# A change to a kernel

A Trainium2 kernel in raw Bass. Each change is traced through the code before it is run; then its result is given, and at the end why.

## The inputs

From the reference program:

~~~python
kernel_name = 'mk_flamingo_gated_d4_seqx_r4_61c94e'
~~~

The reference program's inputs, by name, type and shape:

~~~text
x: float32 [2, 1024, 256]
ctx_1024: float32 [2, 154, 256]
mask_BxS2_bk0: bool [2, 154]
g_xattn: float32 [4]
g_ffn: float32 [4]
L0_xattn_w_q: float32 [256, 256]
L0_xattn_w_k: float32 [256, 256]
L0_xattn_w_v: float32 [256, 256]
L0_ffn_Wr: float32 [256, 8]
L0_ffn_W1: float32 [8, 256, 1024]
L0_ffn_b1: float32 [8, 1024]
L0_ffn_W2: float32 [8, 1024, 256]
L0_ffn_b2: float32 [8, 256]
L1_xattn_ln_x_g: float32 [256]
L1_xattn_ln_x_b: float32 [256]
L1_xattn_ln_l_g: float32 [256]
L1_xattn_ln_l_b: float32 [256]
L1_xattn_q_gamma: float32 [64]
L1_xattn_k_gamma: float32 [64]
L1_xattn_W_q: float32 [256, 256]
L1_xattn_W_kv: float32 [256, 512]
L1_xattn_W_out: float32 [256, 256]
L1_xattn_b_out: float32 [256]
L1_ffn_W1: float32 [8, 256, 512]
L1_ffn_b1: float32 [8, 512]
L1_ffn_W3: float32 [8, 256, 512]
L1_ffn_b3: float32 [8, 512]
L1_ffn_W2: float32 [8, 512, 256]
L1_ffn_b2: float32 [8, 256]
L1_ffn_Wg: float32 [256, 8]
L1_ffn_bg: float32 [8]
L1_ffn_Wf: float32 [256, 256]
L1_ffn_bf: float32 [256]
L2_xattn_w_sim: float32 [768]
L2_xattn_b_sim: float32 [1]
L2_xattn_W_qv: float32 [1024, 256]
L2_xattn_b_qv: float32 [256]
L2_ffn_gate_w: float32 [8, 256]
L2_ffn_gate_b: float32 [8]
L2_ffn_rms_w: float32 [8]
L2_ffn_w1: float32 [8, 256, 512]
L2_ffn_b1: float32 [8, 512]
L2_ffn_w2: float32 [8, 512, 256]
L2_ffn_b2: float32 [8, 256]
L3_xattn_ln_g: float32 [256]
L3_xattn_ln_b: float32 [256]
L3_xattn_Wq: float32 [256, 1024]
L3_xattn_Wkv: float32 [256, 2048]
L3_xattn_Wm: float32 [256, 1024]
L3_xattn_Wo: float32 [1024, 256]
L3_xattn_bo: float32 [256]
L3_ffn_wg: float32 [32, 256]
L3_ffn_w1: float32 [32, 256, 256]
L3_ffn_w2: float32 [32, 256, 256]
L3_ffn_w3: float32 [32, 256, 256]
L3_ffn_sw1: float32 [256, 256]
L3_ffn_sw2: float32 [256, 256]
L3_ffn_sw3: float32 [256, 256]
~~~

## The kernel

This version passes the check below. Parts that the changes do not touch are left out, as marked.

~~~python
from contextlib import ExitStack, contextmanager
import concourse.bass as bass
from concourse import mybir
F32 = mybir.dt.float32
F32R = mybir.dt.float32r
I32 = mybir.dt.int32
U32 = mybir.dt.uint32
ALU = mybir.AluOpType
ACT = mybir.ActivationFunctionType
AX = mybir.AxisListType
P = 128
BATCH, SEQ, D = 2, 1024, 256
# ... lines 13 to 16 left out
CTX = 154
CTX_FIRST = 78
CHUNKS = ((0, CTX_FIRST), (CTX_FIRST, CTX - CTX_FIRST))
EPS = 1e-5
TURN_BANKS = 4
class Steps:
    def __init__(self, engine, sem, first=0):
        self.engine, self.sem, self.first, self.n = engine, sem, first, 0
# ... lines 25 to 27 left out
    def wait(self):
        self.n += 1
        self.engine.wait_ge(self.sem, self.first + self.n)
def tile_of(tensor, t):
    return tensor[:, bass.ds(t, 1), :].rearrange("p a d -> p (a d)")
def expert(weights, e):
    return weights[bass.ds(e, 1), :, :].rearrange("a r c -> (a r) c")
def column(tensor, c):
    return tensor[:, bass.ds(c, 1)]
ROOT_STEPS = 12
NORM_STEPS = TILES + 6 + ROOT_STEPS
def inverse_root(dve, step, out, value, scale, eps, scratch):
    v, half = scratch
    step(dve.tensor_scalar(v, value, scale, eps, ALU.mult, ALU.add))
    step(dve.tensor_scalar(half.bitcast(I32), v.bitcast(I32), 1, None, ALU.logical_shift_right))
    step(dve.tensor_scalar(out.bitcast(I32), half.bitcast(I32), -1.0, float(0x5F3759DF), ALU.mult, ALU.add))
# ... lines 44 to 47 left out
def row_statistics(dve, chip, sem, first, source, twice=False):
    with dve.Fori(0, TILES // 4) as i:
        for u in range(4):
            dve.bn_stats(tile_of(chip.stats, i * 4 + u), tile_of(source, i * 4 + u)).then_inc(sem, 1)
    dve.wait_ge(sem, first + TILES)
    aggregate(dve, sem, first + TILES, chip.stats[:], chip.mean[:], chip.inv_std[:],
              (chip.small_a[:], chip.small_b[:], chip.small_c[:]), twice)
AGGREGATE_STEPS = 6 + ROOT_STEPS
def aggregate(dve, sem, first, stats, mean, inv_std, small, twice=False):
# ... lines 57 to 61 left out
    dve.wait_ge(sem, first + 3)
    step = Steps(dve, sem, first + 3)
# ... lines 64 to 96 left out
    def sb(name, shape, dtype=F32):
        return stack.enter_context(nc.sbuf_tensor(f"{stage}_{name}", shape, dtype))
# ... lines 99 to 101 left out
    def sem(name):
        semaphores.append(nc.alloc_semaphore(name=f"{stage}_{name}"))
        return semaphores[-1]
# ... lines 105 to 113 left out
        sb, _, _ = scope(nc, stack, "chip", clear=False)
# ... lines 115 to 125 left out
        self.before = sb("before", [P, P])
# ... lines 127 to 133 left out
        sb, psum, sem = scope(nc, stack, "setup")
# ... lines 135 to 177 left out
def l0_attention(nc, chip, I):
    with ExitStack() as stack:
        sb, psum, sem = scope(nc, stack, "l0a")
# ... lines 181 to 199 left out
        def steps(engine, run):
            with engine.Fori(0, BATCH_TILES - 1) as i:
# ... lines 202 to 282 left out
        def _(dve):
# ... lines 284 to 290 left out
            def normalize(i):
                for u in range(BATCH):
                    t = i + u * BATCH_TILES
                    dve.tensor_scalar(chip.stage[:, u, :], tile_of(chip.x, t), column(chip.mean, t),
                                      column(chip.inv_std, t), ALU.subtract, ALU.mult).then_inc(staged, 1)
# ... lines 296 to 339 left out
def expert_bases(dve, step, ones, rank, upto, compare, thresholds, tiles, ends, tile_counts):
    experts = tiles.shape[1]
    step(dve.tensor_tensor(compare, spread(upto[:, :, TILES - 1], TILES), thresholds, ALU.is_gt))
    step(dve.tensor_reduce(tiles, compare, AX.X, ALU.add))
    step(dve.tensor_scalar(tiles, tiles, 1.0, None, ALU.max))
    step(dve.tensor_copy(tile_counts, tiles))
    step(dve.tensor_tensor_scan(ends, ones[:, 0:experts], tiles, 0.0, ALU.mult, ALU.add))
    step(dve.tensor_tensor(ends, ends, tiles, ALU.subtract))
    step(dve.scalar_tensor_tensor(rank, spread(ends, TILES), float(P), rank, ALU.mult, ALU.add))
def routing_constants(pool, sem, order, restart, thresholds, ascending):
    experts = order.shape[2]
    step = 1 if ascending else -1
# ... lines 352 to 359 left out
def tiles_of_expert(engine, tile_counts, e, g, max_tiles):
    n = engine.value_load(tile_counts[0:1, bass.ds(e, 1)], min_val=1, max_val=TILES)
    with engine.Fori(0, n):
        yield engine.snap(g, min_val=1, max_val=max_tiles)
        engine.reg_add(g, g, 1)
def one_register(engine, name):
    g = engine.alloc_register(name)
    engine.reg_mov(g, 1)
    return g
# ... lines 369 to 374 left out
def show_slots(dve, step, sem, place, slot, lane, column, lanes, columns, ids, at_column, of_token, at_lane):
# ... lines 376 to 378 left out
    step(dve.tensor_scalar(column, slot, 7, None, ALU.logical_shift_right))
    step(dve.tensor_tensor(at_column, spread(column, width), columns.unsqueeze(1).to_broadcast([P, entries, width]), ALU.is_equal))
# ... lines 381 to 391 left out
def token_table(dve, step, sums, own, spare, table):
    step(dve.scalar_tensor_tensor(spare, sums, 0.0, own.to_broadcast([P, sums.shape[1]]), ALU.is_equal, ALU.mult))
    step(dve.scalar_tensor_tensor(table, sums, float(TOKENS), spare, ALU.add, ALU.add))
ROUTE_BEHIND = 3
def turn_raw_and_route(pe, chip, s, psum, p_logits, p_sums, w, experts, loaded, routed, summed):
    for n in range(TILES + ROUTE_BEHIND):
# ... lines 398 to 403 left out
        if n == ROUTE_BEHIND:
# ... lines 405 to 407 left out
            ins.then_inc(summed, 1)
# ... lines 409 to 422 left out
def l0_ffn(nc, chip, I):
    E, F = 8, 1024
# ... lines 425 to 427 left out
    MAX_TILES = TILES + E - 1
    SLOT_TILES = MAX_TILES + 3
    rows = nc.dram_tensor("l0f_rows", [TOKENS + P, D], F32, kind="Internal").ap()
    sums = nc.dram_tensor("l0f_sums", [TOKENS + P, D], F32, kind="Internal").ap()
    with ExitStack() as stack:
        sb, psum, sem = scope(nc, stack, "l0f")
# ... lines 434 to 438 left out
        logits, exps, chosen, product = (sb(n, [P, TILES, E]) for n in ("logits", "exps", "chosen", "product"))
        order, offset = sb("order", [P, TILES, E]), sb("offset", [P, TILES, E])
# ... lines 441 to 454 stand in the diff
        p_xt = psum("p_xt", [P, 512])
        p_hidden = psum("p_hidden", [P, HB, 512])
        p_y = psum("p_y", [P, 512])
        turn = TurnSemaphores(sem, "t")
        (loaded, b_loaded, b2_loaded, zeroed, rows_kept, constants, norm_steps, b1_turned, b1_kept, routed, exped, chose, ranked, route_steps,
         lanes_shown, inverted, tabled, placed, x_loaded, x_turned, x_kept, h_done, h_kept, y_done, y_kept, y_stored, added, y_free, passed) = (sem(n) for n in (
# ... lines 461 to 467 stand in the diff
        def load_expert(engine, e, u):
            engine.dma_start(w1[:, u, :, :], expert(I["L0_ffn_W1"], e).rearrange("(c p) f -> p c f", p=P)).then_inc(w_loaded[u], 16)
            engine.dma_start(w2[:, u, :, :], expert(I["L0_ffn_W2"], e).rearrange("(c p) d -> p c d", p=P)).then_inc(w_loaded[u], 16)
        @block.sync
        def _(sp):
# ... lines 473 to 483 left out
            sp.wait_ge(all_stored, 1)
            for q in range(4):
                sp.dma_start(fetched[:, 4 * q:4 * (q + 1), :], sums[4 * q * P:4 * (q + 1) * P, :].rearrange("(t p) d -> p t d", p=P)
# ... lines 487 to 518 stand in the diff
            turn_raw_and_route(pe, chip, turn, p_hidden, p_route[:, 0:TILES * E], p_y[:, 448:448 + E], wr, E, (loaded, 16), routed, summed)
            pe.wait_ge(route_steps, 1)
            pe.wait_ge(b_loaded, 16)
            pe.transpose(p_y[:, 0:E * FC], b1_rows[:], chip.ident[0:E * FC, 0:E * FC]).then_inc(b1_turned, 1)
            pe.wait_ge(chose, 1)
            rank_pe(pe, chip, chosen[:], p_route[:, 128:256].rearrange("p (e t) -> p e t", e=E),
                    p_route[:, 256:384].rearrange("p (e t) -> p e t", e=E)).then_inc(ranked, 1)
# ... lines 526 to 537 stand in the diff
                for u in range(2):
                    pe.wait_ge(w_loaded[u], i * 32 + 32)
                    pe.sem_inc(passed, 1)
                    with tiles_of_expert(pe, tile_counts, i * 2 + u, g, MAX_TILES) as at:
                        pe.wait_ge(x_kept, at)
                        for f in range(FC):
                            for c in range(DC):
# ... lines 545 to 551 stand in the diff
                            ins = pe.matmul(p_y[:, 0:D], hidden[:, f, :], w2[:, u, f, :], start=f == 0, stop=f == FC - 1)
                        ins.then_inc(y_done, 1)
        @block.scalar
        def _(act):
# ... lines 556 to 561 left out
            g = one_register(act, "l0f_act_g")
            def run_expert(e, u, reload):
                with tiles_of_expert(act, tile_counts, e, g, MAX_TILES) as at:
                    act.wait_ge(y_done, at)
                    for f in range(FC):
                        act.wait_ge(h_done, at * FC + (f // CB + 1) * CB)
                        act.activation(hidden[:, f, :], p_hidden[:, f // CB, (f % CB) * P:(f % CB + 1) * P], ACT.Gelu,
                                       bias=column(b1, e * FC + f)).then_inc(h_kept, 1)
                if reload:
                    done = act.snap(g, min_val=1, max_val=MAX_TILES + 1)
                    act.wait_ge(y_done, done)
                    load_expert(act, e + 2, u)
            with act.Fori(0, E // 2 - 1) as i:
# ... lines 575 to 579 left out
        def _(dve):
            row_statistics(dve, chip, norm_steps, 0, chip.x)
            step = Steps(dve, route_steps)
            dve.wait_ge(summed, 1)
# ... lines 584 to 598 left out
            dve.wait_ge(b1_turned, 1)
            dve.tensor_copy(b1[:], p_y[:, 0:E * FC]).then_inc(b1_kept, 1)
            dve.wait_ge(ranked, 1)
# ... lines 602 to 608 stand in the diff
            dve.wait_ge(inverted, 1)
            token_table(dve, step, p_route[:, 384:384 + SLOT_TILES], own[:], spare[:], table[:])
            dve.sem_inc(tabled, 1)
            dve.sem_inc(placed, 1)
            dve.wait_ge(b2_loaded, 16)
            dve.sem_inc(y_kept, 1)
# ... lines 615 to 621 stand in the diff
                with tiles_of_expert(dve, tile_counts, e, g, MAX_TILES) as at:
# ... lines 623 to 629 stand in the diff
                    dve.wait_ge(fetched_part[t // 4], 16)
                dve.scalar_tensor_tensor(chip.x[:, t, :], fetched[:, t, :], weight[:, t:t + 1], chip.x[:, t, :],
                                         ALU.mult, ALU.add).then_inc(added, 1)
def l1_ffn(nc, chip, I):
    E, F, K = 8, 512, 2
    FC = F // P
    MAX_TILES = K * TILES + E - 1
    SLOT_TILES = MAX_TILES + 3
    ENTRIES = K * TILES
    rows = nc.dram_tensor("l1f_rows", [TOKENS + P, D], F32, kind="Internal").ap()
    outs = nc.dram_tensor("l1f_outs", [K * TOKENS + P, D], F32, kind="Internal").ap()
    with ExitStack() as stack:
        sb, psum, sem = scope(nc, stack, "l1f")
# ... lines 643 to 649 left out
        order = sb("order", [P, TILES, E])
        offset = sb("offset", [P, TILES, E])
        restart, thresholds, rank, upto, compare = (sb(n, [P, E, TILES]) for n in ("restart", "thresholds", "rank", "upto", "compare"))
# ... lines 653 to 659 stand in the diff
        at_lane = sb("at_lane", [P, ENTRIES, P], F32R)
# ... lines 661 to 667 stand in the diff
        mixed, mixed_t = sb("mixed", [P, 4, D]), sb("mixed_t", [P, 4, D])
        p_route = psum("p_route", [P, 512])
        p_xt = psum("p_xt", [P, 512])
# ... lines 671 to 673 left out
        (loaded, b_loaded, b2_loaded, zeroed, rows_kept, constants, norm_steps, b_turned, b_kept, routed, exped, chose,
         ranked, route_steps, lanes_shown, inverted, placed, x_loaded, x_turned, x_kept, h_done, h3_kept, h13_kept,
         h_kept, y_done, y_kept, y_stored, all_stored, y_free, passed, mix_steps, mixed_turned, mixed_kept, out_done,
         added, biased) = (sem(n) for n in (
            "loaded", "b_loaded", "b2_loaded", "zeroed", "rows_kept", "constants", "norm_steps", "b_turned", "b_kept",
            "routed", "exped", "chose", "ranked", "route_steps", "lanes_shown", "inverted", "placed", "x_loaded",
# ... lines 680 to 686 stand in the diff
            engine.dma_start(w1[:, u, :, :], expert(I["L1_ffn_W1"], e).rearrange("(c p) f -> p c f", p=P)).then_inc(w_loaded[u], 16)
            engine.dma_start(w3[:, u, :, :], expert(I["L1_ffn_W3"], e).rearrange("(c p) f -> p c f", p=P)).then_inc(w_loaded[u], 16)
            engine.dma_start(w2[:, u, :, :], expert(I["L1_ffn_W2"], e).rearrange("(c p) d -> p c d", p=P)).then_inc(w_loaded[u], 16)
# ... lines 690 to 694 left out
        def _(sp):
# ... lines 696 to 709 left out
            load_expert(sp, 1, 1)
            sp.wait_ge(all_stored, 1)
            for q in range(4):
# ... lines 713 to 746 stand in the diff
            turn_raw_and_route(pe, chip, turn, p_h, p_route[:, 0:TILES * E], p_y[:, 448:448 + E], wg, E, (loaded, 32), routed, summed)
            pe.wait_ge(route_steps, 1)
            pe.wait_ge(b_loaded, 32)
            pe.transpose(p_y[:, 0:2 * E * FC], b13_rows[:], chip.ident[0:2 * E * FC, 0:2 * E * FC]).then_inc(b_turned, 1)
            pe.wait_ge(chose, 1)
            rank_pe(pe, chip, chosen[:], p_route[:, 128:256].rearrange("p (e t) -> p e t", e=E),
                    p_route[:, 256:384].rearrange("p (e t) -> p e t", e=E)).then_inc(ranked, 1)
# ... lines 754 to 765 stand in the diff
                for u in range(2):
                    pe.wait_ge(w_loaded[u], i * 48 + 48)
                    pe.sem_inc(passed, 1)
                    with tiles_of_expert(pe, tile_counts, i * 2 + u, g, MAX_TILES) as at:
# ... lines 770 to 772 left out
                        for half in range(2):
                            for bank, w in ((2 + half, w3), (half, w1)):
                                for f in (2 * half, 2 * half + 1):
                                    for c in range(DC):
# ... lines 777 to 783 stand in the diff
                            ins = pe.matmul(p_y[:, 0:D], hidden[:, f, :], w2[:, u, f, :], start=f == 0, stop=f == FC - 1)
                        ins.then_inc(y_done, 1)
# ... lines 786 to 804 left out
        def _(act):
# ... lines 806 to 811 left out
            g = one_register(act, "l1f_act_g")
            def run_expert(e, u, reload):
                with tiles_of_expert(act, tile_counts, e, g, MAX_TILES) as at:
                    act.wait_ge(y_done, at)
                    for first, end in ((0, 2), (2, 3), (3, 4)):
                        act.wait_ge(h13_kept, at * 4 + end)
                        act.activation(hidden[:, first:end, :], h13[:, first:end, :], ACT.Silu).then_inc(h_kept, 1)
                if reload:
                    done = act.snap(g, min_val=1, max_val=MAX_TILES + 1)
                    act.wait_ge(y_done, done)
                    load_expert(act, e + 2, u)
            with act.Fori(0, E // 2 - 1) as i:
# ... lines 824 to 827 left out
            act.wait_ge(all_stored, 1)
# ... lines 829 to 836 left out
        def _(dve):
            row_statistics(dve, chip, norm_steps, 0, chip.x)
            step = Steps(dve, route_steps)
            dve.wait_ge(summed, 1)
# ... lines 841 to 859 left out
            dve.tensor_copy(b13[:], p_y[:, 0:2 * E * FC]).then_inc(b_kept, 1)
            dve.wait_ge(ranked, 1)
# ... lines 862 to 868 stand in the diff
            show_slots(dve, step, lanes_shown, place[:], slot[:], lane[:], column_of[:], lanes[:], columns[:], ids[:], at_column[:], of_token[:], at_lane[:])
            dve.wait_ge(inverted, 1)
# ... lines 871 to 873 left out
            step(dve.scalar_tensor_tensor(in_table[:], padding[:], float(TOKENS), distance[:], ALU.add, ALU.subtract))
            dve.sem_inc(placed, 1)
# ... lines 876 to 881 stand in the diff
            dve.sem_inc(h13_kept, 4)
            step(dve.tensor_scalar(gbf[:], gbf[:], chip.gates[:, 5:6], None, ALU.mult))
# ... lines 884 to 890 stand in the diff
                                  ).then_inc(biased, 1)
            g = one_register(dve, "l1f_dve_g")
            with dve.Fori(0, E) as e:
                with tiles_of_expert(dve, tile_counts, e, g, MAX_TILES) as at:
                    dve.wait_ge(h_kept, at * 3)
                    for half in range(2):
                        dve.wait_ge(h_done, at * 4 + (2 * half + 1))
                        for f in (2 * half, 2 * half + 1):
                            dve.tensor_scalar(h3[:, f, :], p_h[:, 2 + half, (f % 2) * P:(f % 2 + 1) * P],
                                              column(b13, e * FC + (E * FC + f)), None, ALU.add).then_inc(h3_kept, 1)
                        dve.wait_ge(h_done, at * 4 + (2 * half + 2))
                        for f in (2 * half, 2 * half + 1):
                            dve.wait_ge(h3_kept, at * 4 + (f + 1))
                            dve.scalar_tensor_tensor(h13[:, f, :], p_h[:, half, (f % 2) * P:(f % 2 + 1) * P],
                                                     column(b13, e * FC + f), h3[:, f, :], ALU.add, ALU.mult).then_inc(h13_kept, 1)
# ... lines 906 to 912 stand in the diff
                dve.wait_ge(out_done, t + 1)
                dve.scalar_tensor_tensor(chip.x[:, t, :], p_h[:, 2 + t % 2, 0:D], chip.gates[:, 5:6], chip.x[:, t, :],
# ... lines 915 to 930 left out
        sb, psum, sem = scope(nc, stack, "l2a")
# ... lines 932 to 1185 left out
def l2_ffn(nc, chip, I):
    E, F = 8, 512
# ... lines 1188 to 1190 left out
    with ExitStack() as stack:
        sb, psum, sem = scope(nc, stack, "l2f")
# ... lines 1193 to 1216 left out
        def pairs(engine, run):
            with engine.Fori(0, E // 2 - 1) as i:
# ... lines 1219 to 1221 left out
        def _(sp):
# ... lines 1223 to 1229 left out
            with sp.Fori(1, E // 2) as i:
# ... lines 1231 to 1234 left out
        def _(pool):
            with pool.Fori(0, E // 2) as i:
# ... lines 1237 to 1242 left out
        def _(pe):
# ... lines 1244 to 1257 left out
            def run(i, more):
                first = more
                def make_hidden(n):
# ... lines 1261 to 1264 left out
                    if first:
# ... lines 1266 to 1296 left out
        def _(act):
# ... lines 1298 to 1304 left out
            with act.Fori(0, E // 2) as i:
                act.wait_ge(h_kept, i * (2 * BLOCKS * FC) + FC)
                act.copy(b1_pair[:], b1[:, bass.ds(i * (2 * FC), 2 * FC)]).then_inc(pair_kept, 1)
                act.wait_ge(pair_kept, i + 1)
                for n in range(2 * BLOCKS):
                    at = i * (2 * BLOCKS) + n
                    act.wait_ge(y_done, i * (4 * BLOCKS) + max(2 * (n - 1), 0) + (1 + 4 * BLOCKS))
                    for f in range(FC):
                        bias = column(b1_pair, (n // BLOCKS) * FC + f)
# ... lines 1314 to 1320 left out
        def _(dve):
# ... lines 1322 to 1381 left out
            with dve.Fori(0, TILES // 4) as i:
                for u in range(4):
                    t = i * 4 + u
                    dve.scalar_tensor_tensor(tile_of(chip.x, t), tile_of(y, t), column(weight, t), tile_of(chip.x, t),
# ... lines 1386 to 1400 left out
    row, rows = CHUNKS[c - BATCH_TILES]
# ... lines 1402 to 1412 left out
class Uses:
    def __init__(self, names, done, read, maxima):
        self.names, self.done, self.read, self.maxima = names, done, read, maxima
    def bank(self, name):
        return self.names.index(name) % 2
    def done_with(self, name):
        return self.done + (self.names.index(name) + 1)
# ... lines 1420 to 1423 left out
class Attention:
    def __init__(self, sb, psum, sem, projected, gate, split=False, out_t=None):
# ... lines 1426 to 1466 left out
    def uses_before(self, unit):
        first, each = len(self.first_order), len(self.order)
        return unit * each + first, unit * (each // 2) + first // 2
    def cycle(self, unit):
        done, read = self.uses_before(unit)
        return Uses(self.order, done, read, unit * 16 + 16)
    def last(self, unit):
        done, read = self.uses_before(unit)
        return Uses(list(FIRST_OUT + LAST_OUT + OWN_FIRST), done, read, 0)
    def epilogue(self, unit):
        done, read = self.uses_before(unit)
        return Uses(list(OWN_LAST), done + 12, read + 6, 0)
# ... lines 1479 to 1539 left out
        at, end = c * BLOCK, min((c + 1) * BLOCK, KEYS)
# ... lines 1541 to 1548 left out
    at = {}
# ... lines 1550 to 1553 left out
        at[name] = 14 + 2 * j
    at["nA"], at["nB"] = 24, 38
    for j, name in enumerate(LAST_OUT):
        at[name] = 28 + 2 * j
    for j, name in enumerate(OWN_FIRST):
        at[name] = 36 + j
# ... lines 1560 to 1563 left out
    before = uses.read
# ... lines 1565 to 1570 left out
        row, rows = key_chunk(c)
# ... lines 1572 to 1585 left out
        row, rows = key_chunk(c)
# ... lines 1587 to 1600 left out
    for at in range(0, SLOTS_OF_UNIT, a.slots_together):
# ... lines 1602 to 1618 left out
        row, rows = key_chunk(c)
# ... lines 1620 to 1794 left out
def attention_units(engine, pairs, cycle):
    units = BATCH * pairs
    cycle(0, 0, True)
    if pairs > 2:
        with engine.Fori(0, pairs - 2) as i:
# ... lines 1800 to 1811 left out
def l1_attention(nc, chip, I):
    PAIRS = 2
    INNER = 2 * HEAD * PAIRS
# ... lines 1815 to 1818 left out
    with ExitStack() as kept_stack:
        sb, _, sem = scope(nc, kept_stack, "l1a")
# ... lines 1821 to 1828 left out
        with ExitStack() as stack:
# ... lines 1830 to 1875 left out
            def _(pe):
# ... lines 1877 to 1899 left out
                def project_tile(n):
# ... lines 1901 to 1905 left out
                    if t < TILES:
                        source, at, first = chip.xt, t * P, 0
                    else:
                        source, at, first = ctxn_t, (t - TILES) // 2 * CTX + CHUNKS[t % 2][0], INNER
                    for c in range(DC):
                        pe.matmul(pq[0:rows, bank, first:2 * INNER], source[:, c, at:at + rows], w[:, c, first:2 * INNER],
# ... lines 1912 to 1932 left out
            def _(act):
# ... lines 1934 to 1949 left out
                def keep_tile(n):
                    t, bank = in_order[n], n % 2
                    rows, first = tile_rows(t), 0 if t < TILES else INNER
                    act.wait_ge(projected, n + 1)
                    act.copy(qk[0:rows, t, first:2 * INNER], pq[0:rows, bank, first:2 * INNER]).then_inc(qk_kept, 1)
                    if n >= 2:
                        act.wait_ge(reduced, n - 1)
                    act.activation(squares[0:rows, bank, first:2 * INNER], pq[0:rows, bank, first:2 * INNER], ACT.Square).then_inc(squared, 1)
# ... lines 1958 to 1978 left out
            def _(dve):
# ... lines 1980 to 1997 left out
                def add_squares(n):
                    t = in_order[n]
                    rows, first = tile_rows(t), 0 if t < TILES else INNER
                    dve.wait_ge(squared, n + 1)
                    dve.tensor_reduce(sums[0:rows, n, first // HEAD:2 * HEADS],
                                      squares[0:rows, n % 2, first:2 * INNER].rearrange("p (h d) -> p h d", d=HEAD), AX.X, ALU.add
# ... lines 2004 to 2010 left out
                def scale_tile(n):
                    t = in_order[n]
                    rows, first = tile_rows(t), 0 if t < TILES else INNER
                    dve.wait_ge(qk_kept, n + 1)
                    part = qk[0:rows, t, first:2 * INNER].rearrange("p (h d) -> p h d", d=HEAD)
                    dve.tensor_tensor(part, part, spread(inv[0:rows, n, first // HEAD:2 * HEADS], HEAD), ALU.mult).then_inc(scaled, 1)
# ... lines 2017 to 2109 left out
def l3_attention(nc, chip, I):
    PAIRS = 8
    INNER = 2 * HEAD * PAIRS
    SCALE = HEAD ** -0.5
    with ExitStack() as stack:
        sb, psum, sem = scope(nc, stack, "l3a")
# ... lines 2116 to 2124 left out
        def load_weights(sp, pair):
            for k, (name, at) in enumerate((("L3_xattn_Wq", 0), ("L3_xattn_Wkv", 0), ("L3_xattn_Wkv", INNER), ("L3_xattn_Wm", 0))):
                sp.dma_start(w[:, k, :, :], I[name].rearrange("(c p) n -> p c n", p=P)[:, :, bass.ds(pair * P + at, P)]).then_inc(w_loaded, 16)
        def load_w_out(sp, pair):
            sp.dma_start(wo[:], I["L3_xattn_Wo"][bass.ds(pair * P, P), :]).then_inc(wo_loaded, 16)
        def project_pe(pe, bank, name, unit, u):
            if name == "q0" and u == 0:
                first = isinstance(unit, int) and unit == 0
                pe.wait_ge(w_loaded, 64 if first else unit * 32 + 96)
# ... lines 2134 to 2159 left out
        def _(sp):
# ... lines 2161 to 2179 left out
            with sp.Fori(0, PAIRS - 2) as i:
# ... lines 2181 to 2237 left out
def l3_ffn(nc, chip, I, out):
    E, F, K = 32, 256, 4
# ... lines 2240 to 2250 left out
    with ExitStack() as stack:
        sb, psum, sem = scope(nc, stack, "l3f")
# ... lines 2253 to 2265 left out
        scatter_index = sb("scatter_index", [P, K, TILES], I32)
        token_index, row_weight = sb("token_index", [P, 2, 3], I32), sb("row_weight", [P, 2, 3])
# ... lines 2268 to 2272 left out
        (loaded, s_loaded, zeroed, cleared, constants, norm_steps, wg_turned, wg_kept, routed, exped, chose, ranked, route_steps,
         placed, scattered, z_done, z_silu_kept, z_kept, z_out, z_added, x_turned, xt_kept, h_done, silu_kept, h_kept, y_done,
         y_kept, y_free, summed, based, copied, meta_kept, weighed, probs_kept, taken) = (sem(n) for n in (
            "loaded", "s_loaded", "zeroed", "cleared", "constants", "norm_steps", "wg_turned", "wg_kept", "routed", "exped", "chose",
            "ranked", "route_steps", "placed", "scattered", "z_done", "z_silu_kept", "z_kept", "z_out", "z_added", "x_turned",
            "xt_kept", "h_done", "silu_kept", "h_kept", "y_done", "y_kept", "y_free", "summed", "based", "copied", "meta_kept",
            "weighed", "probs_kept", "taken"))
        w_loaded = [sem("w_loaded0"), sem("w_loaded1")]
        x_loaded = [sem("x_loaded0"), sem("x_loaded1")]
# ... lines 2282 to 2285 left out
        def slot_rows(slots, rows, e, u):
            last, n = PIECES[2]
            return ((slots[bass.ds(e * CAP, 2 * P), :].rearrange("(t p) d -> p t d", p=P), rows[:, u, 0:2, :]),
                    (slots[bass.ds(e * CAP + last, n), :], rows[0:n, u, 2, :]))
        def load_rows(sp, e, u):
            for dram, rows in slot_rows(slots_x, x_rows, e, u):
                sp.dma_start(rows, dram).then_inc(x_loaded[u], 16)
        def experts(engine, run):
            with engine.Fori(0, E // 2 - 1) as i:
# ... lines 2295 to 2299 left out
        def _(sp):
# ... lines 2301 to 2316 left out
            def run(e, u, i, more):
                if more:
                    sp.wait_ge(x_turned, e + 1)
# ... lines 2320 to 2324 left out
            sp.wait_ge(summed, 48 * E)
# ... lines 2326 to 2329 left out
        def _(pool):
            pool.sem_inc(y_free, 2)
# ... lines 2332 to 2350 left out
            for k in range(K):
                pool.wait_ge(placed, k + 1)
                for t in range(TILES):
                    pool.indirect_dma_start(slots_x, bass.IndirectOffsetOnAxis(scatter_index[:, k, t:t + 1], 0), x_ext[:, t, :], None
                                            ).then_inc(scattered, 16)
            pool.wait_ge(based, 32)
            def run(e, u, i, more):
                pool.wait_ge(meta_kept, e + 1)
                pool.wait_ge(y_kept, e * 3 + 4)
                pool.sem_inc(taken, 1)
                for j, (at, n) in enumerate(PIECES):
                    pool.indirect_dma_start(sums, bass.IndirectOffsetOnAxis(token_index[0:n, u, j:j + 1], 0), y_rows[0:n, u, j, :], None,
                                            compute_op=ALU.add).then_inc(summed, 16)
                pool.wait_ge(summed, e * 48 + 48)
                pool.sem_inc(y_free, 1)
            experts(pool, run)
        @block.tensor
        def _(pe):
# ... lines 2369 to 2410 left out
            def turn_rows(e, u, i):
                pe.wait_ge(x_loaded[u], i * 32 + 32)
                pe.wait_ge(xt_kept, e * DC + 1)
                for c in range(DC):
                    for j, (at, n) in enumerate(PIECES):
                        ins = pe.transpose(p_xt[:, c, at:at + n], x_rows[0:n, u, j, c * P:(c + 1) * P], chip.ident[0:n, 0:n])
                ins.then_inc(x_turned, 1)
            def run(e, u, i, more):
# ... lines 2419 to 2427 left out
                if more or u == 0:
                    turn_rows(e + 1, 1 - u, i + u)
# ... lines 2430 to 2439 left out
            turn_rows(0, 0, 0)
# ... lines 2441 to 2461 left out
        def _(dve):
# ... lines 2463 to 2524 left out
            def keep_xt(e, u):
                dve.wait_ge(x_turned, e + 1)
                for c in range(DC):
                    dve.tensor_copy(xt[:, u, c, :], p_xt[:, c, 0:CAP]).then_inc(xt_kept, 1)
            def keep_meta(e, u, free):
                dve.wait_ge(x_turned, e + 1)
                dve.wait_ge(y_free, free)
                rows = PIECES[2][1]
                of_expert = bass.ds(e + WEIGHTS_AT, 1)
# ... lines 2534 to 2537 left out
            def run(e, u, i, more):
# ... lines 2539 to 2544 left out
                dve.wait_ge(y_free, e + 1)
# ... lines 2546 to 2577 left out
    arrays, I = {}, {}
# ... lines 2579 to 2581 left out
        I[name] = nc.dram_tensor(f"in_{name}", a.shape, mybir.dt.from_np(a.dtype), kind="ExternalInput").ap()
# ... lines 2583 to 2586 left out
~~~

## The check

Each version is built for the chip and then run in the instruction-level simulator with its race detector on. The run must end, and the outputs must be finite and agree with the reference within bounds. A version can fail by a data race, a semaphore race, a deadlock, NaN or inf, wrong values, a read of memory that it has not written, or a refusal by the build. The simulator fills memory that was never written with NaN and refuses most reads of bytes that still belong to an earlier tile.

## Change 1, to the kernel above

~~~diff
--- before.py
+++ after.py
@@ -441,14 +441,14 @@
         restart, thresholds, rank, upto, compare = (sb(n, [P, E, TILES]) for n in ("restart", "thresholds", "rank", "upto", "compare"))
         best, weight, place = (sb(n, [P, TILES]) for n in ("best", "weight", "place"))
         tiles, ends = sb("tiles", [P, E]), sb("ends", [P, E])
-        tile_counts, all_tiles = sb("tile_counts", [P, E], I32), sb("all_tiles", [P, 1], I32)
+        tile_counts, later_tiles = sb("tile_counts", [P, E], I32), sb("later_tiles", [P, 1], I32)
         slot, lane, column_of = (sb(n, [P, TILES], I32) for n in ("slot", "lane", "column_of"))
         lanes, columns, ids, own = sb("lanes", [P, P], I32), sb("columns", [P, SLOT_TILES], I32), sb("ids", [P, TILES]), sb("own", [P, 1])
         at_column, of_token = sb("at_column", [P, TILES, SLOT_TILES]), sb("of_token", [P, TILES, SLOT_TILES], F32R)
         at_lane = sb("at_lane", [P, TILES, P], F32R)
         spare, table = sb("spare", [P, SLOT_TILES]), sb("table", [P, SLOT_TILES], I32)
         in_index, out_index = sb("in_index", [P, 1], I32), sb("out_index", [P, 1], I32)
-        x_tile, xt_tile = sb("x_tile", [P, D]), sb("xt_tile", [P, D])
+        x_land, x_tile, xt_tile = sb("x_land", [P, D]), sb("x_tile", [P, D]), sb("xt_tile", [P, D])
         hidden, y_tile = sb("hidden", [P, FC, P]), sb("y_tile", [P, D])
         fetched = sb("fetched", [P, TILES, D])
         p_route = psum("p_route", [P, 512])
@@ -461,7 +461,7 @@
             "loaded", "b_loaded", "b2_loaded", "zeroed", "rows_kept", "constants", "norm_steps", "b1_turned", "b1_kept", "routed", "exped", "chose", "ranked",
             "route_steps", "lanes_shown", "inverted", "tabled", "placed", "x_loaded", "x_turned", "x_kept", "h_done", "h_kept", "y_done", "y_kept",
             "y_stored", "added", "y_free", "passed"))
-        all_stored, indexed, taken, summed = sem("all_stored"), sem("indexed"), sem("taken"), sem("summed")
+        all_stored, indexed, out_indexed, first_loaded, x_ready, taken, summed = sem("all_stored"), sem("indexed"), sem("out_indexed"), sem("first_loaded"), sem("x_ready"), sem("taken"), sem("summed")
         fetched_part = [sem(f"fetched{q}") for q in range(4)]
         w_loaded = [sem("w_loaded0"), sem("w_loaded1")]
         block = stack.enter_context(nc.Block())
@@ -487,32 +487,45 @@
                              ).then_inc(fetched_part[q], 16)
         @block.gpsimd
         def _(pool):
-            pool.sem_inc(y_free, 1)
             pool.memset(zeros[:], 0.0).then_inc(zeroed, 1)
             routing_constants(pool, constants, order[:], restart[:], thresholds[:], ascending=False)
             table_constants(pool, constants, lanes[:], columns[:], ids[:])
             pool.iota(own[:], [[0, 1]], base=0, channel_multiplier=1, allow_small_or_imprecise_dtypes=True).then_inc(constants, 1)
+            pool.sem_inc(y_free, 1)
             pool.wait_ge(rows_kept, 80)
             pool.wait_ge(tabled, 1)
-            pool.indirect_dma_start(x_tile[:], None, rows, bass.IndirectOffsetOnAxis(table[:, 0:1], 0)).then_inc(x_loaded, 16)
-            pool.wait_ge(indexed, 1)
-            pool.indirect_dma_start(x_tile[:], None, rows, bass.IndirectOffsetOnAxis(in_index[:], 0)).then_inc(x_loaded, 16)
+            pool.indirect_dma_start(x_tile[:], None, rows, bass.IndirectOffsetOnAxis(table[:, 0:1], 0)).then_inc(first_loaded, 16)
+            pool.indirect_dma_start(x_land[:], None, rows, bass.IndirectOffsetOnAxis(table[:, 1:2], 0)).then_inc(x_loaded, 16)
             pool.wait_ge(placed, 1)
-            count = pool.value_load(all_tiles[0:1, 0:1], min_val=1, max_val=MAX_TILES)
-            g = one_register(pool, "l0f_pool_g")
-            with pool.Fori(0, count):
-                at = pool.snap(g, min_val=1, max_val=MAX_TILES)
-                pool.wait_ge(indexed, at + 1)
+            later = pool.value_load(later_tiles[0:1, 0:1], min_val=1, max_val=MAX_TILES)
+            def move_tile(at, first):
+                pool.wait_ge(x_loaded, at * 16)
                 pool.sem_inc(taken, 1)
-                pool.indirect_dma_start(x_tile[:], None, rows, bass.IndirectOffsetOnAxis(in_index[:], 0)).then_inc(x_loaded, 16)
+                pool.tensor_copy(in_index[:], column(table, at + 1)).then_inc(indexed, 1)
+                pool.wait_ge(x_turned, at)
+                pool.sem_inc(taken, 1)
+                pool.tensor_copy(x_tile[:], x_land[:]).then_inc(x_ready, 1)
+                pool.wait_ge(indexed, at)
+                pool.wait_ge(x_ready, at)
+                pool.sem_inc(taken, 1)
+                pool.indirect_dma_start(x_land[:], None, rows, bass.IndirectOffsetOnAxis(in_index[:], 0)).then_inc(x_loaded, 16)
+                if not first:
+                    pool.wait_ge(y_stored, at * 16 - 16)
+                    pool.sem_inc(y_free, 1)
+                pool.tensor_copy(out_index[:], column(table, at - 1)).then_inc(out_indexed, 1)
                 pool.wait_ge(y_kept, at + 1)
+                pool.wait_ge(out_indexed, at)
                 pool.sem_inc(taken, 1)
                 pool.indirect_dma_start(sums, bass.IndirectOffsetOnAxis(out_index[:], 0), y_tile[:], None).then_inc(y_stored, 16)
-                pool.wait_ge(y_stored, at * 16)
-                pool.sem_inc(y_free, 1)
+            move_tile(1, True)
+            g = one_register(pool, "l0f_pool_g")
+            pool.reg_add(g, g, 1)
+            with pool.Fori(0, later):
+                move_tile(pool.snap(g, min_val=2, max_val=MAX_TILES), False)
                 pool.reg_add(g, g, 1)
-            done = pool.snap(g, min_val=1, max_val=MAX_TILES + 1)
-            pool.wait_ge(x_loaded, done * 16 + 16)
+            done = pool.snap(g, min_val=2, max_val=MAX_TILES + 1)
+            pool.wait_ge(x_loaded, done * 16)
+            pool.wait_ge(y_stored, done * 16 - 16)
             pool.sem_inc(all_stored, 1)
         @block.tensor
         def _(pe):
@@ -526,12 +539,12 @@
             invert_slots(pe, p_route[:, 384:384 + SLOT_TILES], at_lane[:], of_token[:], lanes_shown).then_inc(inverted, 1)
             pe.sem_inc(h_done, FC)
             pe.sem_inc(y_done, 1)
-            def turn_rows(loads):
-                pe.wait_ge(x_loaded, loads)
+            def turn_rows(landed, count):
+                pe.wait_ge(landed, count)
                 for c in range(DC):
                     ins = pe.transpose(p_xt[:, c * P:(c + 1) * P], x_tile[:, c * P:(c + 1) * P], chip.ident[:])
                 ins.then_inc(x_turned, 1)
-            turn_rows(16)
+            turn_rows(first_loaded, 16)
             pe.wait_ge(placed, 1)
             g = one_register(pe, "l0f_pe_g")
             with pe.Fori(0, E // 2) as i:
@@ -545,7 +558,7 @@
                                 ins = pe.matmul(p_hidden[:, f // CB, (f % CB) * P:(f % CB + 1) * P], w1[:, u, c, f * P:(f + 1) * P], xt_tile[:, c * P:(c + 1) * P],
                                                 start=c == 0, stop=c == DC - 1)
                             ins.then_inc(h_done, 1)
-                        turn_rows(at * 16 + 16)
+                        turn_rows(x_ready, at)
                         pe.wait_ge(y_kept, at)
                         for f in range(FC):
                             pe.wait_ge(h_kept, at * FC + (f + 1))
@@ -602,7 +615,7 @@
             within, total = (p_route[:, a:a + E * TILES].rearrange("p (e t) -> p e t", e=E) for a in (128, 256))
             ranks_dve(dve, step, rank[:], upto[:], within, total, restart[:])
             expert_bases(dve, step, chip.ones, rank[:], upto[:], compare[:], thresholds[:], tiles[:], ends[:], tile_counts[:])
-            step(dve.tensor_tensor(all_tiles[:], ends[:, E - 1:E], tiles[:, E - 1:E], ALU.add))
+            step(dve.scalar_tensor_tensor(later_tiles[:], ends[:, E - 1:E], -1.0, tiles[:, E - 1:E], ALU.add, ALU.add))
             step(dve.tensor_tensor(product[:], chosen[:], rank[:].rearrange("p e t -> p t e"), ALU.mult))
             step(dve.tensor_reduce(place[:], product[:], AX.X, ALU.add))
             show_slots(dve, step, lanes_shown, place[:], slot[:], lane[:], column_of[:], lanes[:], columns[:], ids[:], at_column[:], of_token[:], at_lane[:])
@@ -615,7 +628,6 @@
             def keep_turned(turnings):
                 dve.wait_ge(x_turned, turnings)
                 dve.tensor_copy(xt_tile[:], p_xt[:, 0:D]).then_inc(x_kept, 1)
-                dve.tensor_copy(in_index[:], column(table, turnings)).then_inc(indexed, 1)
             keep_turned(1)
             g = one_register(dve, "l0f_dve_g")
             with dve.Fori(0, E) as e:
@@ -623,7 +635,6 @@
                     keep_turned(at + 1)
                     dve.wait_ge(y_done, at + 1)
                     dve.wait_ge(y_free, at)
-                    dve.tensor_copy(out_index[:], column(table, at - 1))
                     dve.tensor_tensor(y_tile[:], p_y[:, 0:D], tile_of(b2, e), ALU.add).then_inc(y_kept, 1)
             for t in range(TILES):
                 if t % 4 == 0:
@@ -653,7 +664,7 @@
         best, total = sb("best", [P, TILES]), sb("total", [P, TILES])
         place, weight = sb("place", [P, ENTRIES]), sb("weight", [P, K, TILES])
         tiles, ends = sb("tiles", [P, E]), sb("ends", [P, E])
-        tile_counts, all_tiles = sb("tile_counts", [P, E], I32), sb("all_tiles", [P, 1], I32)
+        tile_counts, later_tiles = sb("tile_counts", [P, E], I32), sb("later_tiles", [P, 1], I32)
         slot, lane, column_of = (sb(n, [P, ENTRIES], I32) for n in ("slot", "lane", "column_of"))
         lanes, columns, ids, own = sb("lanes", [P, P], I32), sb("columns", [P, SLOT_TILES], I32), sb("ids", [P, ENTRIES]), sb("own", [P, 1])
         at_column, of_token = sb("at_column", [P, ENTRIES, SLOT_TILES]), sb("of_token", [P, ENTRIES, SLOT_TILES], F32R)
@@ -661,7 +672,7 @@
         signed, distance, padding, second = (sb(n, [P, SLOT_TILES]) for n in ("signed", "distance", "padding", "second"))
         in_table, out_table = sb("in_table", [P, SLOT_TILES], I32), sb("out_table", [P, SLOT_TILES], I32)
         in_index, out_index = sb("in_index", [P, 1], I32), sb("out_index", [P, 1], I32)
-        x_tile, xt_tile = sb("x_tile", [P, D]), sb("xt_tile", [P, D])
+        x_land, x_tile, xt_tile = sb("x_land", [P, D]), sb("x_tile", [P, D]), sb("xt_tile", [P, D])
         h3, h13, hidden = sb("h3", [P, FC, P]), sb("h13", [P, FC, P]), sb("hidden", [P, FC, P])
         y_tile = sb("y_tile", [P, D])
         fetched = sb("fetched", [P, K, TILES, D])
@@ -680,7 +691,7 @@
             "x_turned", "x_kept", "h_done", "h3_kept", "h13_kept", "h_kept", "y_done", "y_kept", "y_stored",
             "all_stored", "y_free", "passed", "mix_steps", "mixed_turned", "mixed_kept", "out_done", "added", "biased"))
         w_loaded = [sem("w_loaded0"), sem("w_loaded1")]
-        indexed, taken, summed = sem("indexed"), sem("taken"), sem("summed")
+        indexed, out_indexed, first_loaded, x_ready, taken, summed, out_placed = sem("indexed"), sem("out_indexed"), sem("first_loaded"), sem("x_ready"), sem("taken"), sem("summed"), sem("out_placed")
         fetched_part = [sem(f"fetched{q}") for q in range(4)]
         block = stack.enter_context(nc.Block())
         def load_expert(engine, e, u):
@@ -713,34 +724,48 @@
                 load_outputs(sp, 0, q)
         @block.gpsimd
         def _(pool):
-            pool.sem_inc(y_free, 1)
             pool.memset(zeros[:], 0.0).then_inc(zeroed, 1)
             routing_constants(pool, constants, order[:], restart[:], thresholds[:], ascending=True)
             table_constants(pool, constants, lanes[:], columns[:], ids[:, 0:TILES])
             pool.iota(ids[:, TILES:ENTRIES], [[-P, TILES]], base=TOKENS, channel_multiplier=-1, allow_small_or_imprecise_dtypes=True
                       ).then_inc(constants, 1)
             pool.iota(own[:], [[0, 1]], base=0, channel_multiplier=1, allow_small_or_imprecise_dtypes=True).then_inc(constants, 1)
+            pool.sem_inc(y_free, 1)
             pool.wait_ge(rows_kept, 80)
             pool.wait_ge(placed, 1)
-            pool.indirect_dma_start(x_tile[:], None, rows, bass.IndirectOffsetOnAxis(in_table[:, 0:1], 0)).then_inc(x_loaded, 16)
-            pool.wait_ge(indexed, 1)
-            pool.indirect_dma_start(x_tile[:], None, rows, bass.IndirectOffsetOnAxis(in_index[:], 0)).then_inc(x_loaded, 16)
+            pool.indirect_dma_start(x_tile[:], None, rows, bass.IndirectOffsetOnAxis(in_table[:, 0:1], 0)).then_inc(first_loaded, 16)
+            pool.indirect_dma_start(x_land[:], None, rows, bass.IndirectOffsetOnAxis(in_table[:, 1:2], 0)).then_inc(x_loaded, 16)
             pool.wait_ge(placed, 1)
-            count = pool.value_load(all_tiles[0:1, 0:1], min_val=1, max_val=MAX_TILES)
-            g = one_register(pool, "l1f_pool_g")
-            with pool.Fori(0, count):
-                at = pool.snap(g, min_val=1, max_val=MAX_TILES)
-                pool.wait_ge(indexed, at + 1)
+            later = pool.value_load(later_tiles[0:1, 0:1], min_val=1, max_val=MAX_TILES)
+            def move_tile(at, first):
+                pool.wait_ge(x_loaded, at * 16)
                 pool.sem_inc(taken, 1)
-                pool.indirect_dma_start(x_tile[:], None, rows, bass.IndirectOffsetOnAxis(in_index[:], 0)).then_inc(x_loaded, 16)
+                pool.tensor_copy(in_index[:], column(in_table, at + 1)).then_inc(indexed, 1)
+                pool.wait_ge(x_turned, at)
+                pool.sem_inc(taken, 1)
+                pool.tensor_copy(x_tile[:], x_land[:]).then_inc(x_ready, 1)
+                pool.wait_ge(indexed, at)
+                pool.wait_ge(x_ready, at)
+                pool.sem_inc(taken, 1)
+                pool.indirect_dma_start(x_land[:], None, rows, bass.IndirectOffsetOnAxis(in_index[:], 0)).then_inc(x_loaded, 16)
+                if not first:
+                    pool.wait_ge(y_stored, at * 16 - 16)
+                    pool.sem_inc(y_free, 1)
+                pool.tensor_copy(out_index[:], column(out_table, at - 1)).then_inc(out_indexed, 1)
                 pool.wait_ge(y_kept, at + 1)
+                pool.wait_ge(out_indexed, at)
                 pool.sem_inc(taken, 1)
                 pool.indirect_dma_start(outs, bass.IndirectOffsetOnAxis(out_index[:], 0), y_tile[:], None).then_inc(y_stored, 16)
-                pool.wait_ge(y_stored, at * 16)
-                pool.sem_inc(y_free, 1)
+            pool.wait_ge(out_placed, 1)
+            move_tile(1, True)
+            g = one_register(pool, "l1f_pool_g")
+            pool.reg_add(g, g, 1)
+            with pool.Fori(0, later):
+                move_tile(pool.snap(g, min_val=2, max_val=MAX_TILES), False)
                 pool.reg_add(g, g, 1)
-            done = pool.snap(g, min_val=1, max_val=MAX_TILES + 1)
-            pool.wait_ge(x_loaded, done * 16 + 16)
+            done = pool.snap(g, min_val=2, max_val=MAX_TILES + 1)
+            pool.wait_ge(x_loaded, done * 16)
+            pool.wait_ge(y_stored, done * 16 - 16)
             pool.sem_inc(all_stored, 1)
         @block.tensor
         def _(pe):
@@ -754,12 +779,12 @@
             invert_slots(pe, p_route[:, 384:384 + SLOT_TILES], at_lane[:], of_token[:], lanes_shown).then_inc(inverted, 1)
             pe.sem_inc(h_done, 4)
             pe.sem_inc(y_done, 1)
-            def turn_rows(loads):
-                pe.wait_ge(x_loaded, loads)
+            def turn_rows(landed, count):
+                pe.wait_ge(landed, count)
                 for c in range(DC):
                     ins = pe.transpose(p_xt[:, c * P:(c + 1) * P], x_tile[:, c * P:(c + 1) * P], chip.ident[:])
                 ins.then_inc(x_turned, 1)
-            turn_rows(16)
+            turn_rows(first_loaded, 16)
             pe.wait_ge(placed, 1)
             g = one_register(pe, "l1f_pe_g")
             with pe.Fori(0, E // 2) as i:
@@ -777,7 +802,7 @@
                                         ins = pe.matmul(p_h[:, bank, (f % 2) * P:(f % 2 + 1) * P], w[:, u, c, f * P:(f + 1) * P],
                                                         xt_tile[:, c * P:(c + 1) * P], start=c == 0, stop=c == DC - 1)
                                 ins.then_inc(h_done, 1)
-                        turn_rows(at * 16 + 16)
+                        turn_rows(x_ready, at)
                         pe.wait_ge(y_kept, at)
                         for f in range(FC):
                             pe.wait_ge(h_kept, at * 3 + max(f, 1))
@@ -862,7 +887,7 @@
             within, tile_total = (p_route[:, a:a + E * TILES].rearrange("p (e t) -> p e t", e=E) for a in (128, 256))
             ranks_dve(dve, step, rank[:], upto[:], within, tile_total, restart[:])
             expert_bases(dve, step, chip.ones, rank[:], upto[:], compare[:], thresholds[:], tiles[:], ends[:], tile_counts[:])
-            step(dve.tensor_tensor(all_tiles[:], ends[:, E - 1:E], tiles[:, E - 1:E], ALU.add))
+            step(dve.scalar_tensor_tensor(later_tiles[:], ends[:, E - 1:E], -1.0, tiles[:, E - 1:E], ALU.add, ALU.add))
             for k in range(K):
                 step(dve.tensor_tensor(product[:, k], picked[:, k], rank[:].rearrange("p e t -> p t e"), ALU.mult))
             step(dve.tensor_reduce(place[:], product[:].rearrange("p k t e -> p (k t) e"), AX.X, ALU.add))
@@ -876,6 +901,7 @@
             step(dve.tensor_scalar(second[:], signed[:], 0.0, float(TOKENS), ALU.is_ge, ALU.mult))
             step(dve.tensor_tensor(padding[:], padding[:], second[:], ALU.add))
             step(dve.scalar_tensor_tensor(out_table[:], padding[:], float(TOKENS), distance[:], ALU.add, ALU.subtract))
+            dve.sem_inc(out_placed, 1)
             dve.wait_ge(b2_loaded, 48)
             dve.sem_inc(y_kept, 1)
             dve.sem_inc(h3_kept, 4)
@@ -884,7 +910,6 @@
             def keep_turned(turnings):
                 dve.wait_ge(x_turned, turnings)
                 dve.tensor_copy(xt_tile[:], p_xt[:, 0:D]).then_inc(x_kept, 1)
-                dve.tensor_copy(in_index[:], column(in_table, turnings)).then_inc(indexed, 1)
             keep_turned(1)
             for t in range(0, TILES, 4):
                 dve.tensor_tensor(chip.x[:, t:t + 4, :], chip.x[:, t:t + 4, :], gbf[:].unsqueeze(1).to_broadcast([P, 4, D]), ALU.add
@@ -906,7 +931,6 @@
                     keep_turned(at + 1)
                     dve.wait_ge(y_done, at + 1)
                     dve.wait_ge(y_free, at)
-                    dve.tensor_copy(out_index[:], column(out_table, at - 1))
                     dve.tensor_tensor(y_tile[:], p_y[:, 0:D], tile_of(b2, e), ALU.add).then_inc(y_kept, 1)
             dve.wait_ge(biased, 4)
             def add_output(t):
~~~

### Trace

1. The diff, in order, with L0 and L1 changed alike.
- `all_tiles` becomes `later_tiles`, and `x_land` `[P, D]` joins `x_tile` and `xt_tile`.
- New semaphores are `out_indexed`, `first_loaded`, `x_ready`, and in L1 `out_placed`.
- GpSimd: `y_free` is incremented after the iotas. The first gather goes to `x_tile` on `first_loaded`, and the second to `x_land` on `x_loaded`. `move_tile` copies `in_index`, `x_tile` and `out_index`, and issues the gather and the scatter. It is peeled for `at = 1`, then looped `later` times.
- TensorE: `turn_rows` takes a semaphore and a count, `(first_loaded, 16)` and then `(x_ready, at)`.
- VectorE: the tile count is reduced by one. Both index copies go. L1 gains `dve.sem_inc(out_placed, 1)`.

2. New memory and operands.
`x_land` is 256 fp32, 1 KiB per partition, and is opened in two scopes. The full total cannot be formed from the printed lines, but the growth is small. GpSimd's new copies touch only SBUF tensors (`table`, `in_table`, `out_table`, indices, `x_land`, `x_tile`), so its lack of a PSUM path is not met. Each copy keeps its partitions, and the int32 indices are far below 2^24. At most four semaphores are added to a scope, against the 256 on the core, of which some are reserved.

3. Is `later_tiles` the right count?
`expert_bases` leaves `ends` exclusive through `ends - tiles`. The new line computes `(ends + -1.0) + tiles`, which is total minus one. Every expert has at least one tile because of `ALU.max` with 1.0, so total is at least 8 and later at least 7. That satisfies `min_val=1`. It is still one `step`, so the `route_steps` numbering does not move. The GpSimd `value_load` follows `placed`, which VectorE increments after that step.

4. Register walk.
`one_register` sets g to 1 and `reg_add` makes it 2. The loop runs total-1 times with at = 2..total, and g ends at total+1. In L0 the maximum is 15, so `done` is at most 16 = `MAX_TILES + 1`. The largest table column is at+1 = 16, inside `SLOT_TILES` = 18. In L1 the bound is 39, the column 40, and the width 42.

5. Do the loads match the columns?
Column 0 goes to `x_tile`, and load 1 into `x_land` is column 1. In move 1, `x_loaded` 16 is met, `in_index` becomes column 2, `x_tile` receives column 1, and load 2 fetches column 2. In move 5, load 5 holds column 5 and column 6 is requested. In the last move, column total goes to `x_tile` and column total+1 is fetched. The old code also reached column total+1. There are total+1 loads on `x_loaded`, matching `done * 16`.

6. Can `x_tile` be overwritten while TensorE reads it?
The initial turn waits for `first_loaded` and raises `x_turned` to 1. Move 1 waits for `x_turned` 1 before its copy, which raises `x_ready` to 1. The turn in tile 1 waits for that and raises `x_turned` to 2. For a middle at, the copy follows turn number at, and the next turn follows copy number at. The first gather's write is ordered before copy 1 through the same chain: `first_loaded`, turn, `x_turned`. Both directions are closed.

7. Can `x_land` or `in_index` change under a DMA?
The next gather is behind `pool.wait_ge(x_ready, at)`, so the `x_land` read has completed. It is also behind `pool.wait_ge(indexed, at)`, so the index has landed. The following `in_index` copy is behind `x_loaded` at at*16, the completion of the gather that used the old index. The Trainium skill's DMA page warns that two DMAs sharing a semaphore can fill each other's count. Only one `x_loaded` gather is outstanding, and the first gather has its own `first_loaded`.

8. `out_index` and `y_tile`.
For at = 1 nothing used `out_index` before. For at = 2 the copy follows `y_stored` 16, scatter 1 complete. The scatter waits for `out_indexed` at and for `y_kept` at+1. The latter is the initial increment plus at tile writes, so y tile at is present. `y_free` is 1 initially and becomes at after scatter at-1, matching VectorE's `dve.wait_ge(y_free, at)`. Scatters into the shared padding rows also stay ordered, since scatter at comes after `y_stored` at*16-16. The final wait is `done * 16 - 16` = total*16, all the scatters, before `all_stored`.

9. Are the tables ready in time?
L0: `tabled` follows `token_table`, whose steps wait for completion; both index copies read that `table`. L1: `placed` follows `in_table`, and the new `out_placed` follows the `out_table` step. The line `pool.wait_ge(out_placed, 1)` stands before `move_tile(1, True)`, so the out copy cannot run early.

10. Does the new order form a cycle?
In tile at, TensorE needs `x_ready` at before its turn. GpSimd reaches that copy only after move at-1 has obtained `y_kept` at, which is VectorE's result for tile at-1. That needs `y_done` at and `y_free` at-1, both from tile at-1 or earlier. Then VectorE's `keep_turned(at + 1)` needs this turn, and move at's late wait for `y_kept` at+1 needs VectorE after it. GpSimd has issued the `x_tile` copy before that late wait. At at = 1, `x_turned` 1 comes from the turn ahead of the loop. `y_free` for at = 2 is released before move 2 waits for `y_kept` 3. The chain always points backwards.

11. What did the removed VectorE copies protect?
They raised `indexed`, now raised only by GpSimd, and separated neighbouring instructions. `xt_tile` write at+1 still follows `x_turned` at+1, which follows TensorE's `x_kept` at wait and its matmuls. The Trainium skill's TensorE page says matmuls complete in program order, so the increment on the last transpose covers the earlier reads of `xt_tile`. Consecutive `y_tile` writes are separated by `y_free`. In L1 the residual additions after `keep_turned(1)` use none of the removed outputs.

12. Tail and semaphore sources.
`x_loaded`, `x_ready`, `indexed`, `out_indexed` and `y_stored` each have one ordered stream of increments. `y_free` is incremented only on GpSimd, and its move past the iotas changes time only. `scope`'s clearing is among the omitted lines; the last gather and scatter are awaited before the block ends.

13. Weighing.
No printed line leaves a fault. The riskiest new access is GpSimd's copy into `x_tile`, which TensorE is also reading; `pool.wait_ge(x_turned, at)` on one side and `turn_rows(x_ready, at)` on the other close it. A remaining uncertainty is the builder's treatment of register-addressed GpSimd copies, and no printed line points against it. The forecast is a pass.

Verdict before the run: it passes the check (chance of passing: 85 in 100).

### Result

The version passed the check. It also gave the right result on a Trainium2 chip.

## Why change 1 passed

A near version failed with a data race:

~~~text
RaceCondition: Single-core race (core 0)
READ(l1f_out_table) without proper synchronization with prior op WRITE(l1f_out_table) which is DVE instruction #717, but this READ is only synchronized with DVE instructions through #714.
[cut]
~~~

From that version to this one:

~~~diff
--- before.py
+++ after.py
@@ -692,5 +692,5 @@
             "all_stored", "y_free", "passed", "mix_steps", "mixed_turned", "mixed_kept", "out_done", "added", "biased"))
         w_loaded = [sem("w_loaded0"), sem("w_loaded1")]
-        indexed, out_indexed, first_loaded, x_ready, taken, summed = sem("indexed"), sem("out_indexed"), sem("first_loaded"), sem("x_ready"), sem("taken"), sem("summed")
+        indexed, out_indexed, first_loaded, x_ready, taken, summed, out_placed = sem("indexed"), sem("out_indexed"), sem("first_loaded"), sem("x_ready"), sem("taken"), sem("summed"), sem("out_placed")
         fetched_part = [sem(f"fetched{q}") for q in range(4)]
         block = stack.enter_context(nc.Block())
@@ -757,4 +757,5 @@
                 pool.sem_inc(taken, 1)
                 pool.indirect_dma_start(outs, bass.IndirectOffsetOnAxis(out_index[:], 0), y_tile[:], None).then_inc(y_stored, 16)
+            pool.wait_ge(out_placed, 1)
             move_tile(1, True)
             g = one_register(pool, "l1f_pool_g")
@@ -901,4 +902,5 @@
             step(dve.tensor_tensor(padding[:], padding[:], second[:], ALU.add))
             step(dve.scalar_tensor_tensor(out_table[:], padding[:], float(TOKENS), distance[:], ALU.add, ALU.subtract))
+            dve.sem_inc(out_placed, 1)
             dve.wait_ge(b2_loaded, 48)
             dve.sem_inc(y_kept, 1)
~~~

The easiest place to break is GpSimd's new `pool.tensor_copy(out_index[:], column(out_table, at - 1))` in the second feed-forward layer. It stands before `pool.wait_ge(y_kept, at + 1)`, so that wait cannot protect it. VectorE raises `placed` after `in_table`, but writes `second`, updates `padding` and writes `out_table` only afterwards. In the passing code, `dve.sem_inc(out_placed, 1)` follows the `out_table` step and `pool.wait_ge(out_placed, 1)` precedes `move_tile(1, True)`, so all trips are covered.

The near version lacks exactly this semaphore, its wait and its increment. Its message says a read of `l1f_out_table` is ordered only through DVE instruction #714, while the write is #717. The read is likely this copy in the first move; #714 is likely the `in_table` write, with three steps after it.

Before the change VectorE filled `out_index` itself, after its own stepped table writes. The first layer needs no second semaphore: both its indices come from `table`, complete before `tabled`. The deciding rule, that an access on another engine needs a wait before it on a signal raised after the write that it reads, comes from the message and the code. The near version on a chip: not run.

The trace in hindsight. The forecast was right. Step 9 decided it: it names `out_placed` after the `out_table` step and the wait before the first move, the very lines that the near version lacks.

Step 4 is false for the first layer: "the maximum is 15", "`done` is at most 16", column 16 and "`SLOT_TILES` = 18". There `p_route[:, 0:TILES * E]` ends where the ranges of width E * TILES begin, at 128, so TILES is 16 with E = 8. The maximum is 23, `done` 24, the largest column 24, the width 26. The bounds still hold. Step 11's "They raised `indexed`" holds only for the `in_index` copy: the removed `out_index` copy carried no increment.

Step 9's "whose steps wait for completion" rests on the left-out body of `Steps`. The passing runs settle that doubt and step 13's on register-addressed copies.

To carry over. When a copy of a table column moves from the engine that wrote the table to another engine, check that the semaphore awaited there is raised after that table's last write, not after an earlier table's. Check too that the wait stands before the copy rather than only before the later DMA.
